# A change to a kernel

A Trainium2 kernel in Tile. Each change is traced through the code before it is run; then its result is given, and at the end why.

## The inputs

From the reference program:

~~~python
kernel_name = 'mk_pixart_seq_d2_seqx_r4_0e4c78'
~~~

The reference program's inputs, by name, type and shape:

~~~text
x: float32 [4, 512, 256]
cond_1024: float32 [4, 256]
ctx_1024: float32 [4, 64, 256]
mask_BxS2_bf0: bool [4, 64]
L0_xcond_ada_w: float32 [256, 1536]
L0_xcond_ada_b: float32 [1536]
L0_xcond_qkv_w: float32 [256, 768]
L0_xcond_qkv_b: float32 [768]
L0_xcond_sa_proj_w: float32 [256, 256]
L0_xcond_sa_proj_b: float32 [256]
L0_xcond_q_w: float32 [256, 256]
L0_xcond_q_b: float32 [256]
L0_xcond_kv_w: float32 [256, 512]
L0_xcond_kv_b: float32 [512]
L0_xcond_ca_proj_w: float32 [256, 256]
L0_xcond_ca_proj_b: float32 [256]
L0_xcond_fc1_w: float32 [256, 1024]
L0_xcond_fc1_b: float32 [1024]
L0_xcond_fc2_w: float32 [1024, 256]
L0_xcond_fc2_b: float32 [256]
L1_xcond_W_mod: float32 [256, 1536]
L1_xcond_b_mod: float32 [1536]
L1_xcond_W_qkv: float32 [256, 768]
L1_xcond_b_qkv: float32 [768]
L1_xcond_W_proj: float32 [256, 256]
L1_xcond_b_proj: float32 [256]
L1_xcond_W_qc: float32 [256, 256]
L1_xcond_b_qc: float32 [256]
L1_xcond_W_kvc: float32 [256, 512]
L1_xcond_b_kvc: float32 [512]
L1_xcond_W_cproj: float32 [256, 256]
L1_xcond_b_cproj: float32 [256]
L1_xcond_W_mlp1: float32 [256, 1024]
L1_xcond_b_mlp1: float32 [1024]
L1_xcond_W_mlp2: float32 [1024, 256]
L1_xcond_b_mlp2: float32 [256]
~~~

## The kernel

This version passes the check below. Lines that stand in the diff are not repeated here, as marked.

~~~python
from contextlib import ExitStack, nullcontext
import concourse.bass as bass
import concourse.tile as tile
from concourse import mybir
from concourse.masks import make_identity
from concourse._compat import with_exitstack
F32 = mybir.dt.float32
F32R = mybir.dt.float32r
I32 = mybir.dt.int32
AF = mybir.ActivationFunctionType
ALU = mybir.AluOpType
AX = mybir.AxisListType
PSUM = bass.MemoryType.PSUM
B, N, D, S, DF = 4, 512, 256, 64, 1024
NT = N // 128
EPS = 1e-6
SCALE = 0.25
BIG = 1e30
def rowb(ap, n=128):
    return ap.unsqueeze(0).broadcast_to([n, ap.shape[-1]])
def raw(ap):
    return ap.bitcast(F32)
class Stream:
    def __init__(self, gen, ahead=None):
        self.gen, self.used, self.done, self.ahead = gen, 0.0, False, ahead
    def step(self):
        try:
            with self.ahead() if self.ahead else nullcontext():
                self.used += next(self.gen) or 1.0
        except StopIteration:
            self.done = True
def side_by_side(*streams):
    live = [[s, s.used, q, r] for s, q, r in streams if not s.done]
    while live:
        e = min(live, key=lambda e: (e[0].used - e[1]) / (e[2] * e[3]))
        s, start, quota, _ = e
        if s.used - start >= quota - 1e-6:
            live.remove(e)
            continue
        s.step()
        if s.done:
            live.remove(e)
def run(gen):
    for _ in gen:
        pass
@with_exitstack
def tile_pixart2(ctx: ExitStack, tc: tile.TileContext, a: dict, out: bass.AP):
    nc = tc.nc
    pe, dve, act, pool, sp = nc.tensor, nc.vector, nc.scalar, nc.gpsimd, nc.sync
    const = ctx.enter_context(tc.tile_pool(name="const", bufs=1))
    wts = ctx.enter_context(tc.tile_pool(name="wts", bufs=1))
    work = ctx.enter_context(tc.tile_pool(name="work", bufs=2))
    psum = ctx.enter_context(tc.tile_pool(name="psum", bufs=2, space=PSUM))
    dram = ctx.enter_context(tc.tile_pool(name="dram", bufs=2, space=bass.MemoryType.DRAM))
    def bank(name, tag):
        return psum.tile([128, 512], F32, name=name, tag=tag, bufs=2 if tag in ("S", "ST") else 1)
# ... lines 57 to 64 stand in the diff
    condT = const.tile([128, 2, B], F32, name="condT")
    siluT = const.tile([128, 2, B], F32, name="siluT")
    one1 = const.tile([1, 128], F32R, name="one1")
    keep = const.tile([128, B], F32, name="keep")
    pair = const.tile([128, 32], F32, name="pair")
    pool.memset(pair, 0.0)
    for u in range(2):
        pool.memset(pair[64 * u:64 * u + 64, 16 * u:16 * u + 16], 1.0)
    mrow = const.tile([1, B * S], F32R, name="mrow")
    Qs = [const.tile([128, 2, 512], F32R, name=f"Qs{i}") for i in range(NQ)]
    Ks = [const.tile([128, 2, 512], F32R, name=f"Ks{i}") for i in range(NQ)]
    Kd = [dram.tile([128, 2, 2, B * S], F32, name=f"Kd{l}", bufs=1) for l in range(2)]
    Vd = [dram.tile([B, 128, 8, 32], F32, name=f"Vd{l}", bufs=1) for l in range(2)]
    L0 = dict(pre="L0_xcond_", mod="ada_w", modb="ada_b", qkv="qkv_w", qkvb="qkv_b", sp="sa_proj_w", spb="sa_proj_b",
              q="q_w", qb="q_b", kv="kv_w", kvb="kv_b", cp="ca_proj_w", cpb="ca_proj_b",
              f1="fc1_w", f1b="fc1_b", f2="fc2_w", f2b="fc2_b", lnctx=False, mask=True, gelu=AF.Gelu)
    L1 = dict(pre="L1_xcond_", mod="W_mod", modb="b_mod", qkv="W_qkv", qkvb="b_qkv", sp="W_proj", spb="b_proj",
              q="W_qc", qb="b_qc", kv="W_kvc", kvb="b_kvc", cp="W_cproj", cpb="b_cproj",
              f1="W_mlp1", f1b="b_mlp1", f2="W_mlp2", f2b="b_mlp2", lnctx=True, mask=False, gelu=AF.Gelu_apprx_tanh)
    LAY = (L0, L1)
    def inp(l, k):
        return a[LAY[l]["pre"] + LAY[l][k]]
    latest = []
    def split_into(wh, wl, src, ncol, nm, tag):
        nk = wh.shape[1]
        if ncol <= 256:
            pieces = [(slice(c, c + 2), slice(0, ncol)) for c in range(0, nk, 2)]
        else:
            pieces = [(slice(c, c + 1), slice(f, min(ncol, f + 512))) for f in range(0, ncol, 512) for c in range(nk)]
        for i, (cs, fs) in enumerate(pieces):
            shape = [cs.stop - cs.start, fs.stop - fs.start]
            stg = work.tile([128] + shape, F32, name=f"stg{nm}{i}", tag=tag, bufs=TB[tag])
            sp.dma_start(out=stg, in_=src[:, cs, fs])
            dve.tensor_copy(wh[:, cs, fs], stg)
            pool.tensor_tensor(wl[:, cs, fs], stg, raw(wh[:, cs, fs]), ALU.subtract)
            yield
    def load_split(l, key, nk, ncol, tag):
        wh = wts.tile([128, nk, ncol], F32R, name=f"{key}H{l}", tag=f"{key}H")
        wl = wts.tile([128, nk, ncol], F32R, name=f"{key}L{l}", tag=f"{key}L")
        W[l][key] = wh, wl
        yield from split_into(wh, wl, inp(l, key).rearrange("(c p) f -> p c f", p=128), ncol, f"{key}{l}", tag)
    def load_cols(l, key, n):
        t = wts.tile([128, n], F32, name=f"{key}c{l}", tag=f"{key}c")
        sp.dma_start(out=t, in_=inp(l, key).rearrange("(j p) -> p j", p=128))
        return t
    def load_row(l, key, lo, hi):
        t = wts.tile([128, hi - lo], F32, name=f"{key}r{l}", tag=f"{key}r")
        sp.dma_start(out=t, in_=rowb(inp(l, key)[lo:hi]))
        return t
    W = [dict(m={}), dict(m={})]
    def load_qkv(l, tag):
        W[l]["qkvbc"] = load_cols(l, "qkvb", 6)
# ... lines 117 to 123 stand in the diff
        yield from load_split(l, "q", 2, D, tag)
    def load_cp(l, tag):
        W[l]["cpbr"] = load_row(l, "cpb", 0, D)
        yield from load_split(l, "cp", 2, D, tag)
    def load_f1(l, tag):
# ... lines 129 to 135 stand in the diff
        for i, ((lh, ll), (rh, rl)) in enumerate(zip(lhs, rhs)):
            pe.matmul(out=out, lhsT=lh, rhs=rh, start=start and i == 0, stop=False)
            pe.matmul(out=out, lhsT=lh, rhs=rl, start=False, stop=False)
            pe.matmul(out=out, lhsT=ll, rhs=rh, start=False, stop=stop and i == n - 1)
    def tchunks(T, lo, hi):
        return [(T[:, 0, c, lo:hi], T[:, 1, c, lo:hi]) for c in range(2)]
    def wchunks(w, lo, hi):
        return [(w[0][:, c, lo:hi], w[1][:, c, lo:hi]) for c in range(w[0].shape[1])]
    def mod_cols(l, names):
        w = inp(l, "mod").rearrange("(c p) f -> p c f", p=128)
        m = W[l]["m"]
        if "mb" not in m:
            m["mb"] = load_cols(l, "modb", 12)
        mb = m["mb"]
        for name in names:
            i = dict(sh_a=0, s1_a=1, sh_m=3, s1_m=4)[name]
            wt = work.tile([128, 2, 256], F32, name=f"mw{l}{i}", tag="g1", bufs=TB["g1"])
            sp.dma_start(out=wt, in_=w[:, :, i * 256:(i + 1) * 256])
            t = wts.tile([128, 2, B], F32, name=f"{name}{l}", tag=f"{name}{l}")
            ps = bank(f"modp{l}{i}", "h1")
            for j in range(2):
                for c in range(2):
                    pe.matmul(out=ps[:, j * 4:j * 4 + 4], lhsT=wt[:, c, j * 128:(j + 1) * 128], rhs=siluT[:, c, :],
                              start=c == 0, stop=c == 1)
            for j in range(2):
                if name[1] == "1":
                    dve.tensor_scalar(t[:, j, :], ps[:, j * 4:j * 4 + 4], mb[:, 2 * i + j:2 * i + j + 1], 1.0, ALU.add, ALU.add)
                else:
                    dve.tensor_scalar(t[:, j, :], ps[:, j * 4:j * 4 + 4], mb[:, 2 * i + j:2 * i + j + 1], None, ALU.add)
            m[name] = t
# ... lines 166 to 172 stand in the diff
            for c in range(2):
# ... lines 174 to 182 stand in the diff
        st = work.tile([128, n, 6], F32, name=f"st{nm}", tag="st" + tg)
        mv = work.tile([128, n, 2], F32, name=f"mv{nm}", tag="mv" + tg)
        for t in range(n):
            dve.bn_stats(st[:, t, :], xt[:, t, :])
            dve.bn_aggr(mv[:, t, :], st[:, t, :])
        ve = work.tile([128, n], F32, name=f"ve{nm}", tag="ve" + tg)
        pool.tensor_scalar(ve, mv[:, :, 1], EPS, None, ALU.add)
        rs = work.tile([128, n], F32, name=f"rs{nm}", tag="rs" + tg)
        pool.tensor_tensor(rs, ve, mhalf[:, 0:n], ALU.pow)
        for t in range(n):
            dve.tensor_scalar(out[:, t, :], xt[:, t, :], mv[:, t, 0:1], rs[:, t:t + 1], ALU.subtract, ALU.mult)
    def turn2(ps, rows):
        for c in range(2):
            for t in range(2):
                pe.transpose(ps[:, c * 256 + t * 128:c * 256 + (t + 1) * 128], rows[:, t, c * 128:(c + 1) * 128], ident)
        return ps.rearrange("p (c n) -> p c n", c=2)
    def parts(H, L, y, lo=pool):
        dve.tensor_copy(H, y)
        lo.tensor_tensor(L, y, raw(H), ALU.subtract)
    def modulated(T, at, pt, b, sh, s1, nm, tag, lo=pool):
        y = work.tile([128, 2, 256], F32, name=f"y{nm}", tag=tag, bufs=TB[tag])
        for c in range(2):
            act.activation(y[:, c, :], pt[:, c, :], AF.Identity, bias=sh[:, c, b:b + 1], scale=s1[:, c, b:b + 1])
# ... lines 206 to 212 stand in the diff
            return bank(name, tags[nb[0] % len(tags)])
        l, b, nm = job.l, job.b, f"a{job.n}"
        m = W[l]["m"]
        w, bc = W[l]["qkv"], W[l]["qkvbc"]
        T = work.tile([128, 2, 2, 512], F32R, name=f"T{nm}", tag="T", bufs=1)
        for hf in range(2):
            xn = work.tile([128, 2, D], F32, name=f"xn{nm}{hf}", tag="xp", bufs=TB["xp"])
            ln_rows(xn, x[b][:, 2 * hf:2 * hf + 2, :], 2, f"{nm}{hf}", "p")
            yield 1
            pt = turn2(pbank(f"lnp{nm}{hf}"), xn)
            modulated(T, hf * 256, pt, b, m["sh_a"], m["s1_a"], f"{nm}{hf}", "xp", lo)
            yield 1
        job.qd = dram.tile([256, 3, 512], F32R, name=f"qd{job.n}", tag="qd", bufs=4)
        job.kd = dram.tile([256, 3, 512], F32R, name=f"kd{job.n}", tag="kd", bufs=4)
        Tc = tchunks(T, 0, 512)
        for j in range(2):
            for k, dst in ((0, job.qd), (2, job.kd)):
                un = f"{'qk'[k // 2]}{nm}{j}"
                ps = pbank(f"pr{un}")
                prods(ps, wchunks(w, (k + j) * 128, (k + j + 1) * 128), Tc)
                y = work.tile([128, 512], F32, name=f"y{un}", tag="xp", bufs=TB["xp"])
                act.activation(y, ps, AF.Identity, bias=bc[:, k + j:k + j + 1])
                cmp = work.tile([128, 2, 512], F32R, name=f"cmp{un}", tag="cmp", bufs=NC)
                parts(cmp[:, 0, :], cmp[:, 1, :], y, lo)
                put_rows(dst, cmp, j, k == 0)
                yield 6
        for t2 in range(2):
            ps = pbank(f"vp{nm}{t2}")
            for i in range(2):
                t = 2 * t2 + i
                prods(ps[:, i * 256:(i + 1) * 256], tchunks(T, t * 128, (t + 1) * 128), wchunks(w, 512, 768))
            for i in range(2):
                if 1 < job.n < B:
                    v = work.tile([128, 16, 17], F32, name=f"V{nm}{2 * t2 + i}", tag="xp", bufs=TB["xp"])
                else:
                    v = work.tile([128, 16, 17], F32, name=f"V{nm}{2 * t2 + i}", tag="V", bufs=8)
                pool.memset(v[:, :, 16:17], 1.0)
                r = lambda ap: ap.rearrange("p (h d) -> p h d", d=16)
                dve.tensor_tensor(v[:, :, 0:16], r(ps[:, i * 256:(i + 1) * 256]), r(W[l]["bv"]), ALU.add)
                if 1 < job.n < B:
                    vd = dram.tile([128, 16 * 17], F32, name=f"Vs{nm}{2 * t2 + i}", bufs=1)
                    sp.dma_start(out=vd, in_=v.rearrange("p h d -> p (h d)"))
                    v = vd
                job.V.append(v)
            yield 6
    def put_rows(dst, cmp, j, is_q):
        d = dst[128 * j:128 * j + 128]
        if is_q:
            sp.dma_start(out=raw(d[:, 0:2, :]), in_=raw(cmp))
            sp.dma_start(out=raw(d[:, 2, :]), in_=raw(cmp[:, 0, :]))
        else:
            sp.dma_start(out=raw(d[:, 0:2, :]), in_=raw(cmp[:, 0, :]).unsqueeze(1).broadcast_to([128, 2, 512]))
            sp.dma_start(out=raw(d[:, 2, :]), in_=raw(cmp[:, 1, :]))
    def stack(job, qd):
        n = (4 * job.n + qd) % NQ
        for dst, src in ((Qs[n], job.qd), (Ks[n], job.kd)):
            v = src.rearrange("(q i p r) g n -> q p (r g) i n", q=4, i=2, p=2)
            for par in range(2):
                ins = sp.dma_start(out=raw(dst[64 * par:64 * par + 48, :, :]), in_=raw(v[qd, par])).ins
        latest[:] = [ins]
        job.QK[qd] = (Qs[n], Ks[n])
    def self_pass1(job, qd):
        nm = f"s{job.n}_{qd}"
        Q, K = job.QK[qd]
        mx = work.tile([128, 16], F32, name=f"mx{nm}", tag="mx")
        for i in range(2):
            for qt in range(4):
                for par in range(2):
                    r = 64 * par
                    s = bank(f"S{nm}{i}{par}{qt}", "S")
                    pe.matmul(out=s, lhsT=Q[r:r + 62, i, qt * 128:(qt + 1) * 128], rhs=K[r:r + 62, i, :], start=True, stop=True)
                    k = par * 8 + i * 4 + qt
                    dve.tensor_reduce(mx[:, k:k + 1], s, AX.X, ALU.max, negate=True)
                    yield 1
        mhl = work.tile([128, 2, 2, 8], F32R, name=f"mhl{nm}", tag="mhl")
        mp = mx.rearrange("p (r k) -> p r k", r=2)
        dve.tensor_copy(mhl[:, :, 0, :], mp)
        dve.tensor_tensor(mhl[:, :, 1, :], mp, raw(mhl[:, :, 0, :]), ALU.subtract)
        pm = bank(f"pm{nm}", "S")
        pe.transpose(pm[0:32, 0:128], raw(mhl).rearrange("p r u k -> p (r u k)"), ident)
        mr = work.tile([32, 128], F32R, name=f"mr{nm}", tag="mr", bufs=1)
        act.copy(mr, pm[0:32, 0:128])
        for par in range(2):
            r = 64 * par + 62
            ins = sp.dma_start(out=raw(Q[r:r + 2, :, :]), in_=raw(mr[16 * par:16 * par + 16, :])).ins
        latest[:] = [ins]
        yield 1
    def self_pass2(job, qd):
        nm = f"t{job.n}_{qd}"
        Q, K = job.QK[qd]
        for kt in range(4):
            P = []
            for g in range(4):
                i, par = g // 2, g % 2
                r = 64 * par
                st = bank(f"ST{nm}{kt}{g}", "ST")
                pe.matmul(out=st, lhsT=K[r:r + 64, i, kt * 128:(kt + 1) * 128], rhs=Q[r:r + 64, i, :], start=True, stop=True)
                p = work.tile([128, 512], F32, name=f"P{nm}{kt}{g}", tag="P", bufs=NP)
                e = act.activation(p, st, AF.Exp, scale=SCALE).ins
                P.append(p)
                yield 1
            for g in range(4):
                mm = pe.matmul(out=pv[32 * g:32 * g + 17, :], lhsT=job.V[kt][:, 4 * qd + g, :], rhs=P[g], start=kt == 0, stop=kt == 3).ins
                if g == 0:
                    tc.add_manual_dep(mm, e.name, mybir.DependencyInfo(mybir.DependencyClass.Sync, mybir.DependencyReason.DATA),
                                      reason="side by side")
            yield 4
        oraw = work.tile([128, 512], F32, name=f"or{nm}", tag="oraw", bufs=1)
        act.copy(oraw, pv)
        pt = bank(f"op{nm}", "ST")
        for qt in range(4):
            pe.transpose(pt[:, qt * 128:(qt + 1) * 128], oraw[:, qt * 128:(qt + 1) * 128], ident)
        rl = work.tile([128, 4, 4, 1], F32, name=f"rl{nm}", tag="rl")
        lv = pt.rearrange("p (t g c) -> p t g c", t=4, g=4)
        dve.reciprocal(rl, lv[:, :, :, 16:17])
        ov = job.otok.rearrange("p t (q g d) -> p t q g d", q=4, g=4)
# ... lines 329 to 450 stand in the diff
                yield 2
            if i >= 1:
                turn(units[i - 1])
                yield 1
# ... lines 455 to 477 stand in the diff
            for i in range(2):
# ... lines 479 to 502 stand in the diff
        kt = work.tile([128, 2, 2, 512], F32R, name=f"kvT{l}", tag="G", bufs=1)
# ... lines 504 to 510 stand in the diff
        cv = a["ctx_1024"].rearrange("(i b) s d -> i b s d", b=2)
        for i in range(2):
            for bb in range(2):
# ... lines 514 to 520 stand in the diff
            pd = pt[:, c, :].rearrange("p (b s) -> p b s", b=B)
            for u in range(2):
                act.copy(Td[:, 0, c, :, u, :], pd)
                dve.tensor_tensor(Td[:, 1, c, :, u, :], pd, raw(Td[:, 0, c, :, u, :]), ALU.subtract)
        yield
        tk = [(Td[:, 0, c, :, 0, :], Td[:, 1, c, :, 0, :]) for c in range(2)]
        for j in range(2):
            ps = bank(f"kcp{nm}{j}", "h0")[:, 0:256]
            prods(ps, wchunks(kvw, j * 128, (j + 1) * 128), tk)
            y = work.tile([128, 2, 256], F32, name=f"kcy{nm}{j}", tag="g0", bufs=TB["g0"])
            act.activation(y[:, 0, :], ps, AF.Identity, bias=kvbc[:, j:j + 1])
            kc = work.tile([128, 2, 256], F32R, name=f"kcs{nm}{j}", tag="kc", bufs=1)
            parts(kc[:, 0, :], kc[:, 1, :], y[:, 0, :])
            sp.dma_start(out=Kd[l][:, j], in_=raw(kc))
            yield
        for b in range(B):
            ps = bank(f"vcp{nm}{b}", "h0")
            prods(ps[:, 0:256], [(T[:, 0, c, b * 128:(b + 1) * 128], T[:, 1, c, b * 128:(b + 1) * 128]) for c in range(2)],
                  wchunks(kvw, 256, 512))
            vt = work.tile([128, 8, 32], F32, name=f"vt{nm}{b}", tag="Vc", bufs=1)
            pool.memset(vt, 0.0)
            r = lambda ap: ap.rearrange("p (i u d) -> p i u d", u=2, d=16)
            for u in range(2):
                us = slice(64 * u, 64 * u + 64)
                dve.tensor_tensor(vt[us, :, 16 * u:16 * u + 16], r(ps[us, 0:256])[:, :, u, :], r(bvc[us])[:, :, u, :], ALU.add)
            sp.dma_start(out=Vd[l][b], in_=vt)
            yield
    sp.dma_start(out=x[0], in_=a["x"][0].rearrange("(t p) d -> p t d", p=128))
    for c in range(2):
        sp.dma_start(out=condT[:, c, :], in_=a["cond_1024"][:, c * 128:(c + 1) * 128].rearrange("b p -> p b"))
    act.activation(siluT, condT, AF.Silu)
# ... lines 552 to 558 stand in the diff
    for t, e in zip(Qs + Ks, [dve, dve, pool] * 2):
        e.memset(raw(t), 0.0)
    dve.memset(pv, 0.0)
# ... lines 562 to 568 stand in the diff
    mc = const.tile([128, B], I32, name="mc")
# ... lines 570 to 582 stand in the diff
            sp.dma_start(out=x[b], in_=a["x"][b].rearrange("(t p) d -> p t d", p=128))
            yield
        yield from mod_rows(0)
        yield from load_sp(0, "g1")
        yield from cross_prep(0)
        yield from load_q(0, "g1")
        yield from load_cp(0, "g1")
        yield from mod_cols(0, ("sh_m", "s1_m"))
        yield from load_f1(0, "g1")
        yield from load_f2(0, "g1")
# ... lines 593 to 609 stand in the diff
            beside.append((Stream(prepare(), None), QZ))
        if n == 0:
            early = (c for k in range(1, B) for c in pre(jobs[k], PTAGS))
            beside.append((Stream(early, lead(PP, n)), QE))
        elif n + 1 < B:
            for t in range(4):
                v = work.tile([128, 16, 17], F32, name=f"V{n + 1}_{t}", tag="V", bufs=8)
                sp.dma_start(out=v.rearrange("p h d -> p (h d)"), in_=jobs[n + 1].V[t])
                jobs[n + 1].V[t] = v
        elif n + 1 < NJ:
# ... lines 620 to 648 stand in the diff
def kernel(**inputs):
    import numpy as _np
    import concourse.bacc as _bacc
    import concourse.tile as _tile
    from concourse import mybir as _mybir
    from concourse.bass_utils import run_bass_kernel_spmd as _run
    nc = _bacc.Bacc("TRN2", target_bir_lowering=False, num_devices=1)
    arrays, args = {}, {}
    for name, v in inputs.items():
        v = _np.ascontiguousarray(v)
        if v.dtype.kind == "b":
            wide = _np.zeros(v.shape + (4,), _np.uint8)
            wide[..., 0] = v.view(_np.uint8)
            v = wide.view(_np.int32)[..., 0]
        arrays[f"in_{name}_dram"] = v
        args[name] = nc.dram_tensor(f"in_{name}_dram", v.shape, _mybir.dt.from_np(v.dtype), kind="ExternalInput").ap()
    outs = []
    for i, (shape, dtype) in enumerate(_OUTS):
        dt = _mybir.dt.from_np(_np.dtype(dtype))
        outs.append(nc.dram_tensor(f"out_{i}_dram", shape, dt, kind="ExternalOutput").ap())
    with _tile.TileContext(nc, schedule_with_timeline_sim=True) as tc:
        tile_pixart2(tc, args, outs[0])
    r = _run(nc, [arrays], core_ids=[0])
    return r.results[0]["out_0_dram"]
~~~

## The check

Each version is built for the chip and then run in the instruction-level simulator with its race detector on. The run must end, and the outputs must be finite and agree with the reference within bounds. A version can fail by a data race, a semaphore race, a deadlock, NaN or inf, wrong values, a read of memory that it has not written, or a refusal by the build. The simulator fills memory that was never written with NaN and refuses most reads of bytes that still belong to an earlier tile. Tile gives a tile its slot at its first write; tiles of one tag take their slots in the order in which the code first writes them, while other ready work may be reordered; a deadlock over slots is found when the kernel is built.

## Change 1, to the kernel above

~~~diff
--- before.py
+++ after.py
@@ -57,8 +57,7 @@
     pv = bank("pv", "pv")
     ident = const.tile([128, 128], F32, name="ident")
     make_identity(nc, ident)
-    blk = const.tile([128, 8], F32, name="blk")
-    dve.tensor_reduce(blk, ident.rearrange("p (h r) -> p h r", h=8), AX.X, ALU.add)
+    Kb = const.tile([128, 2, 2, 512], F32R, name="Kb")
     mhalf = const.tile([128, 4], F32, name="mhalf")
     pool.memset(mhalf, -0.5)
     x = [const.tile([128, NT, D], F32, name=f"x{b}") for b in range(B)]
@@ -117,7 +116,6 @@
         W[l]["bv"] = load_row(l, "qkvb", 512, 768)
         yield from load_split(l, "qkv", 2, 768, tag)
     def load_sp(l, tag):
-        W[l]["spbr"] = load_row(l, "spb", 0, D)
         yield from load_split(l, "sp", 2, D, tag)
     def load_q(l, tag):
         W[l]["qbc"] = load_cols(l, "qb", 2)
@@ -129,7 +127,6 @@
         W[l]["f1bc"] = load_cols(l, "f1b", 8)
         yield from load_split(l, "f1", 2, DF, tag)
     def load_f2(l, tag):
-        W[l]["f2br"] = load_row(l, "f2b", 0, D)
         yield from load_split(l, "f2", 8, D, tag)
     def prods(out, lhs, rhs, start=True, stop=True):
         n = len(lhs)
@@ -166,7 +163,7 @@
             yield
     def mod_rows(l):
         w = inp(l, "mod").rearrange("(c p) f -> p c f", p=128)
-        for name, i in (("g_a", 2), ("g_m", 5)):
+        for name, i, bias in (("g_a", 2, "spb"), ("g_m", 5, "f2b")):
             wt = work.tile([128, 2, 256], F32, name=f"mw{l}{i}", tag="g1", bufs=TB["g1"])
             sp.dma_start(out=wt, in_=w[:, :, i * 256:(i + 1) * 256])
             ps = bank(f"modp{l}{i}", "h1")
@@ -174,9 +171,11 @@
                 pe.matmul(out=ps[0:B, 0:256], lhsT=siluT[:, c, :], rhs=wt[:, c, :], start=c == 0, stop=c == 1)
             bt = work.tile([B, 2, 256], F32, name=f"mgb{l}{i}", tag="g1", bufs=TB["g1"])
             sp.dma_start(out=bt[:, 0, :], in_=rowb(inp(l, "modb")[i * 256:(i + 1) * 256], B))
-            dve.tensor_tensor(bt[:, 1, :], ps[0:B, 0:256], bt[:, 0, :], ALU.add)
-            gd = dram.tile([B, 256], F32, name=f"{name}d{l}", tag=f"{name}d{l}", bufs=1)
-            sp.dma_start(out=gd, in_=bt[:, 1, :])
+            sp.dma_start(out=bt[:, 1, :], in_=rowb(inp(l, bias), B))
+            dve.tensor_tensor(bt[:, 0, :], ps[0:B, 0:256], bt[:, 0, :], ALU.add)
+            dve.tensor_tensor(bt[:, 1, :], bt[:, 0, :], bt[:, 1, :], ALU.mult)
+            gd = dram.tile([B, 512], F32, name=f"{name}d{l}", tag=f"{name}d{l}", bufs=1)
+            sp.dma_start(out=gd, in_=bt.rearrange("b u d -> b (u d)"))
             W[l]["m"][name] = gd
             yield
     def ln_rows(out, xt, n, nm, tg):
@@ -206,7 +205,7 @@
         parts(T[:, 0, :, at:at + 256], T[:, 1, :, at:at + 256], y, lo)
     class Job:
         pass
-    def pre(job, tags=("mq",), lo=pool):
+    def pre(job, tags=("h0",), lo=pool):
         nb = [0]
         def pbank(name):
             nb[0] += 1
@@ -329,122 +328,134 @@
         dve.tensor_tensor(ov[:, :, qd], lv[:, :, :, 0:16], rl.broadcast_to([128, 4, 4, 16]), ALU.mult)
         yield 1
     def gate_row(l, name, b, nm):
-        g = work.tile([128, D], F32, name=f"{name}{nm}", tag=name, bufs=1)
-        sp.dma_start(out=g, in_=W[l]["m"][name][b:b + 1, :].broadcast_to([128, D]))
+        g = work.tile([128, 2, D], F32, name=f"{name}{nm}", tag=name, bufs=1)
+        sp.dma_start(out=g.rearrange("p u d -> p (u d)"), in_=W[l]["m"][name][b:b + 1, :].broadcast_to([128, 2 * D]))
         return g
     def cross_keys(job):
         l, b, nm = job.l, job.b, f"x{job.n}"
-        kc = work.tile([128, 2, 2, 1, S], F32, name=f"kc{nm}", tag="kc", bufs=1)
-        sp.dma_start(out=kc[:, :, :, 0, :], in_=Kd[l][:, :, :, b * S:(b + 1) * S])
+        for g in range(8):
+            rows = slice(16 * g, 16 * g + 16)
+            sp.dma_start(out=raw(Kb[rows, :, :, S * g:S * (g + 1)]), in_=Kd[l][rows, :, :, b * S:(b + 1) * S])
         job.Vc = work.tile([128, 8, 32], F32, name=f"Vc{nm}", tag="Vc", bufs=1)
         sp.dma_start(out=job.Vc, in_=Vd[l][b])
-        job.Kb = work.tile([128, 2, 2, 512], F32R, name=f"Kb{nm}", tag="Kb", bufs=1)
-        for j in range(2):
-            for h in range(2):
-                pool.tensor_tensor(job.Kb[:, j, h].rearrange("p (g k) -> p g k", g=8), kc[:, j, h].broadcast_to([128, 8, S]),
-                                   blk.unsqueeze(2).broadcast_to([128, 8, S]), ALU.mult)
-    def post(job, hf, tags):
-        l, b, nm = job.l, job.b, f"p{job.n}_{hf}_"
-        w, m = W[l], W[l]["m"]
-        sx = x[b][:, 2 * hf:2 * hf + 2, :]
-        g, nb = f"g{hf}", [0]
-        def hbank(name):
-            nb[0] += 1
-            return bank(name, tags[nb[0] % len(tags)])
-        def new_T(un):
-            return work.tile([128, 2, 2, 256], F32R, name=f"T{un}{nm}", tag=f"T{hf}", bufs=1)
-        def tmp(un, shape=(2, 256)):
-            return work.tile([128] + list(shape), F32, name=f"{un}{nm}", tag=g, bufs=TB[g])
-        def next_weights(load):
-            if l == 0 and b == B - 1:
+    class Half:
+        def __init__(self, job, hf, lane, nm):
+            self.tags, self.g, self.tT, self.bT, self.tO = lane
+            self.job, self.hf, self.nm, self.nb = job, hf, f"{nm}{job.n}_{hf}_", 0
+            self.sx = x[job.b][:, 2 * hf:2 * hf + 2, :]
+        def bank(self, name):
+            self.nb += 1
+            return bank(f"{name}{self.nm}", self.tags[self.nb % len(self.tags)])
+        def T(self, un):
+            return work.tile([128, 2, 2, 256], F32R, name=f"T{un}{self.nm}", tag=self.tT, bufs=self.bT)
+        def tmp(self, un, shape=(2, 256)):
+            return work.tile([128] + list(shape), F32, name=f"{un}{self.nm}", tag=self.g, bufs=TB[self.g])
+        def next_weights(self, load):
+            job = self.job
+            if job.l == 0 and job.b == B - 1:
                 job.used[load] = job.used.get(load, 0) + 1
                 if job.used[load] == 2:
-                    run(load(1, g))
-        def rows_T(rows, un):
-            T = new_T(un)
-            pt = turn2(hbank(f"tp{un}{nm}"), rows)
+                    run(load(1, self.g))
+        def rows_T(self, rows, un):
+            T = self.T(un)
+            pt = turn2(self.bank(f"tp{un}"), rows)
             act.copy(T[:, 0], pt)
             dve.tensor_tensor(T[:, 1], pt, raw(T[:, 0]), ALU.subtract)
             return T
-        def project(T, wk, un):
-            ps = hbank(f"{un}{nm}")
+        def project(self, T, wk, un):
+            ps = self.bank(un)
             for i in range(2):
                 prods(ps[:, i * 256:(i + 1) * 256], tchunks(T, i * 128, (i + 1) * 128), wchunks(wk, 0, D))
             return ps.rearrange("p (t d) -> p t d", t=2)
-        def add_gated(ps, bias, gate, un):
-            t = tmp(f"gt{un}")
-            dve.tensor_tensor(t, ps, bias.unsqueeze(1).broadcast_to([128, 2, D]), ALU.add)
-            pool.tensor_tensor(t, t, gate.unsqueeze(1).broadcast_to([128, 2, D]), ALU.mult)
-            pool.tensor_tensor(sx, sx, t, ALU.add)
+        def gate(self, name):
+            g = gate_row(self.job.l, name, self.job.b, self.nm)
+            pool.tensor_tensor(self.sx, self.sx, g[:, 1:2, :].broadcast_to([128, 2, D]), ALU.add)
+            return g[:, 0:1, :].broadcast_to([128, 2, D])
+        def add_gated(self, ps, gate, un):
+            t = self.tmp(f"gt{un}")
+            dve.tensor_tensor(t, ps, gate, ALU.mult)
+            for i in range(2):
+                fast(self.job).tensor_tensor(self.sx[:, i, :], self.sx[:, i, :], t[:, i, :], ALU.add)
+    def fast(job):
+        return dve if job.n == NJ - 1 else pool
+    def stage_a(job, hf, lane, laneq):
+        o, oq = Half(job, hf, lane, "p"), Half(job, hf, laneq, "p")
+        l, b, nm, w, sx = job.l, job.b, o.nm, W[job.l], o.sx
+        gate = o.gate("g_a")
+        T = o.rows_T(job.otok[:, 2 * hf:2 * hf + 2, :], "o")
+        yield 1
+        o.add_gated(o.project(T, w["sp"], "sp"), gate, "a")
+        yield 3
+        o.next_weights(load_sp)
         if hf == 0:
-            job.g_a = gate_row(l, "g_a", b, nm)
             cross_keys(job)
-        T = rows_T(job.otok[:, 2 * hf:2 * hf + 2, :], "o")
-        yield 1
-        add_gated(project(T, w["sp"], "sp"), w["spbr"], job.g_a, "a")
-        yield 3
-        next_weights(load_sp)
-        xn = tmp("xc")
-        ln_rows(xn, sx, 2, f"c{nm}", g)
-        yield 1
-        T = rows_T(xn, "c")
+        xn = o.tmp("xc")
+        ln_rows(xn, sx, 2, f"c{nm}", o.g)
+        yield 1
+        T = o.rows_T(xn, "c")
         pool.tensor_tensor(sx, sx, w["cpbr"].unsqueeze(1).broadcast_to([128, 2, D]), ALU.add)
         yield 1
-        ps = hbank(f"qc{nm}").rearrange("p (j n) -> p j n", j=2)
-        y = tmp("yq")
+        ps = o.bank("qc").rearrange("p (j n) -> p j n", j=2)
+        y = o.tmp("yq")
         for j in range(2):
             prods(ps[:, j, :], wchunks(w["q"], j * 128, (j + 1) * 128), tchunks(T, 0, 256))
         for j in range(2):
             act.activation(y[:, j, :], ps[:, j, :], AF.Identity, bias=w["qbc"][:, j:j + 1])
-        Q = work.tile([128, 2, 2, 256], F32R, name=f"Q{nm}", tag=f"T{hf}", bufs=1)
-        parts(Q[:, 0], Q[:, 1], y)
+        job.Q[hf] = Q = oq.T("q")
+        parts(Q[:, 0], Q[:, 1], y, fast(job))
+        o.next_weights(load_q)
+        job.done["a", hf] = True
         yield 3
-        next_weights(load_q)
-        oT = work.tile([128, 2, 256], F32, name=f"oT{nm}", tag=f"oT{hf}", bufs=1)
+    def stage_b(job, hf, lane):
+        while ("a", hf) not in job.done:
+            lanes["a"].step()
+        o = Half(job, hf, lane, "p")
+        l, b, nm, w, sx, Q = job.l, job.b, o.nm, W[job.l], o.sx, job.Q[hf]
+        oT = work.tile([128, 2, 256], F32, name=f"oT{nm}", tag=o.tO, bufs=1)
         units = [(qt, j) for qt in range(2) for j in range(2)]
         E, Pt = {}, {}
         def scores(u):
             qt, j = u
             un = f"{nm}{qt}{j}"
-            s = hbank(f"cS{un}")
+            s = o.bank(f"cS{qt}{j}")
             qh, ql = (Q[:, h, j, qt * 128:(qt + 1) * 128] for h in range(2))
             masked = LAY[l]["mask"]
             sv = s.rearrange("p (h k) -> p h k", h=8)
-            pe.matmul(out=s, lhsT=qh, rhs=job.Kb[:, j, 0], start=True, stop=False)
-            pe.matmul(out=s, lhsT=qh, rhs=job.Kb[:, j, 1], start=False, stop=False)
-            pe.matmul(out=s, lhsT=ql, rhs=job.Kb[:, j, 0], start=False, stop=not masked)
+            pe.matmul(out=s, lhsT=qh, rhs=Kb[:, j, 0], start=True, stop=False)
+            pe.matmul(out=s, lhsT=qh, rhs=Kb[:, j, 1], start=False, stop=False)
+            pe.matmul(out=s, lhsT=ql, rhs=Kb[:, j, 0], start=False, stop=not masked)
             if masked:
                 pe.matmul(out=sv, lhsT=one1, rhs=mrow[:, b * S:(b + 1) * S].unsqueeze(1).broadcast_to([1, 8, S]),
                           start=False, stop=True)
-            mx = work.tile([128, 8], F32, name=f"mxx{un}", tag="mx" + g)
+            mx = work.tile([128, 8], F32, name=f"mxx{un}", tag="mx" + o.g)
             dve.tensor_reduce(mx, sv, AX.X, ALU.max)
-            e = tmp(f"E{un}", (8, S))
+            e = o.tmp(f"E{qt}{j}", (8, S))
             dve.tensor_tensor(e, sv, mx.unsqueeze(2).broadcast_to([128, 8, S]), ALU.subtract)
             act.activation(e, e, AF.Exp, scale=SCALE)
             E[u] = e
         def turn(u):
             un = f"{nm}{u[0]}{u[1]}"
             ef = E.pop(u).rearrange("p h k -> p (h k)")
-            pt = hbank(f"cT{un}")
+            pt = o.bank(f"cT{u[0]}{u[1]}")
             for i in range(4):
                 pe.transpose(pt[:, i * 128:(i + 1) * 128], ef[:, i * 128:(i + 1) * 128], ident)
-            p = tmp(f"cP{un}", (512,))
+            p = o.tmp(f"cP{u[0]}{u[1]}", (512,))
             if LAY[l]["mask"]:
                 act.mul(p, pt, keep[:, b:b + 1])
             else:
                 act.copy(p, pt)
             Pt[u] = p
         def values(qt):
-            o = hbank(f"cO{nm}{qt}").rearrange("p (v j n) -> p v j n", v=2, j=2)
+            ov = o.bank(f"cO{qt}").rearrange("p (v j n) -> p v j n", v=2, j=2)
             for j in range(2):
                 p = Pt.pop((qt, j))
                 for v in range(2):
                     for i in range(4):
-                        pe.matmul(out=o[32 * i:32 * i + 32, v, j, :], lhsT=pair if v else job.Vc[:, 4 * j + i, :],
+                        pe.matmul(out=ov[32 * i:32 * i + 32, v, j, :], lhsT=pair if v else job.Vc[:, 4 * j + i, :],
                                   rhs=p[:, i * 128:(i + 1) * 128], start=True, stop=True)
             rl = work.tile([128, 2, 128], F32, name=f"rlx{nm}{qt}", tag="rlx", bufs=1)
-            dve.reciprocal(rl, o[:, 1])
-            dve.tensor_tensor(oT[:, :, qt * 128:(qt + 1) * 128], o[:, 0], rl, ALU.mult)
+            dve.reciprocal(rl, ov[:, 1])
+            dve.tensor_tensor(oT[:, :, qt * 128:(qt + 1) * 128], ov[:, 0], rl, ALU.mult)
         for i in range(len(units) + 1):
             if i < len(units):
                 scores(units[i])
@@ -455,23 +466,28 @@
                 if i % 2 == 0:
                     values(units[i - 1][0])
                     yield 2
-        T = new_T("x")
-        parts(T[:, 0], T[:, 1], oT)
-        yield 1
-        dve.tensor_tensor(sx, project(T, w["cp"], "cp"), sx, ALU.add)
+        T = o.T("x")
+        parts(T[:, 0], T[:, 1], oT, fast(job))
+        yield 1
+        dve.tensor_tensor(sx, o.project(T, w["cp"], "cp"), sx, ALU.add)
+        o.next_weights(load_cp)
+        job.done["b", hf] = True
         yield 3
-        next_weights(load_cp)
-        if hf == 0:
-            job.g_m = gate_row(l, "g_m", b, nm)
-        xn = tmp("xm")
-        ln_rows(xn, sx, 2, f"m{nm}", g)
-        yield 1
-        T = new_T("m")
-        modulated(T, 0, turn2(hbank(f"tpm{nm}"), xn), b, m["sh_m"], m["s1_m"], f"m{nm}", g)
-        yield 1
-        G = work.tile([128, 8, 256], F32, name=f"G{nm}", tag="T" if hf else "G", bufs=1)
+    def stage_c(job, hf, lane):
+        while ("b", hf) not in job.done:
+            lanes["b"].step()
+        o = Half(job, hf, lane, "b")
+        l, b, nm, w, m = job.l, job.b, o.nm, W[job.l], W[job.l]["m"]
+        xn = o.tmp("xm")
+        ln_rows(xn, o.sx, 2, f"m{nm}", o.g)
+        gate = o.gate("g_m")
+        yield 1
+        T = o.T("m")
+        modulated(T, 0, turn2(o.bank("tpm"), xn), b, m["sh_m"], m["s1_m"], f"m{nm}", o.g, fast(job))
+        yield 1
+        G = work.tile([128, 8, 256], F32, name=f"G{nm}", tag=o.tO, bufs=1)
         for f2 in range(4):
-            ps = hbank(f"f1{nm}{f2}")
+            ps = o.bank(f"f1{f2}")
             for i in range(2):
                 f = 2 * f2 + i
                 prods(ps[:, i * 256:(i + 1) * 256], wchunks(w["f1"], f * 128, (f + 1) * 128), tchunks(T, 0, 256))
@@ -479,24 +495,24 @@
                 f = 2 * f2 + i
                 act.activation(G[:, f, :], ps[:, i * 256:(i + 1) * 256], AF.Identity, bias=w["f1bc"][:, f:f + 1])
             yield 3
-        next_weights(load_f1)
+        o.next_weights(load_f1)
         act.activation(G, G, LAY[l]["gelu"])
-        ps = hbank(f"f2{nm}")
+        ps = o.bank("f2")
         for f2 in range(4):
             fs = slice(2 * f2, 2 * f2 + 2)
-            H = work.tile([128, 2, 256], F32R, name=f"H{nm}{f2}", tag=f"H{hf}", bufs=HB)
-            L = work.tile([128, 2, 256], F32R, name=f"L{nm}{f2}", tag=f"L{hf}", bufs=HB)
-            parts(H, L, G[:, fs, :], dve if f2 in FD else pool)
+            H = work.tile([128, 2, 256], F32R, name=f"H{nm}{f2}", tag="H", bufs=HB)
+            L = work.tile([128, 2, 256], F32R, name=f"L{nm}{f2}", tag="L", bufs=HB)
+            parts(H, L, G[:, fs, :], dve if f2 in FD else fast(job))
             for i in range(2):
                 prods(ps[:, i * 256:(i + 1) * 256],
                       [(H[:, u, i * 128:(i + 1) * 128], L[:, u, i * 128:(i + 1) * 128]) for u in range(2)],
                       [(w["f2"][0][:, 2 * f2 + u, :], w["f2"][1][:, 2 * f2 + u, :]) for u in range(2)],
                       start=f2 == 0 and i == 0, stop=f2 == 3 and i == 1)
             yield 3
-        add_gated(ps.rearrange("p (t d) -> p t d", t=2), w["f2br"], job.g_m, "m")
+        o.add_gated(ps.rearrange("p (t d) -> p t d", t=2), gate, "m")
         if l == 1:
-            sp.dma_start(out=out[b].rearrange("(t p) d -> p t d", p=128)[:, 2 * hf:2 * hf + 2, :], in_=sx)
-        next_weights(load_f2)
+            sp.dma_start(out=out[b].rearrange("(t p) d -> p t d", p=128)[:, 2 * hf:2 * hf + 2, :], in_=o.sx)
+        o.next_weights(load_f2)
         yield 1
     def cross_prep(l):
         nm = f"k{l}"
@@ -504,7 +520,7 @@
         kvw = (kt[:, 0], kt[:, 1])
         yield from split_into(kt[:, 0], kt[:, 1], inp(l, "kv").rearrange("(c p) f -> p c f", p=128), 512, f"kv{l}", "g0")
         kvbc = load_cols(l, "kvb", 4)
-        bvc = work.tile([128, D], F32, name=f"bvc{l}", tag="oT0", bufs=1)
+        bvc = work.tile([128, D], F32, name=f"bvc{l}", tag="oT", bufs=1)
         sp.dma_start(out=bvc, in_=rowb(inp(l, "kvb")[256:512]))
         yield
         ct = work.tile([128, 2, D], F32, name=f"ctx{l}", tag="g0", bufs=TB["g0"])
@@ -514,7 +530,7 @@
                 sp.dma_start(out=ct[64 * bb:64 * bb + 64, i, :], in_=cv[i, bb])
         if LAY[l]["lnctx"]:
             ln_rows(ct, ct, 2, nm, "g0")
-        T = work.tile([128, 2, 2, 512], F32R, name=f"T{nm}", tag="Kb", bufs=1)
+        T = Kb
         Td = T.rearrange("p h c (b u s) -> p h c b u s", b=B, u=2)
         pt = turn2(bank(f"ctp{nm}", "h0"), ct)
         for c in range(2):
@@ -552,7 +568,7 @@
     run(mod_cols(0, ("sh_a", "s1_a")))
     run(load_qkv(0, "g0"))
     sp.dma_start(out=x[1], in_=a["x"][1].rearrange("(t p) d -> p t d", p=128))
-    ones = work.tile([2, 8, 128], F32R, name="ones", tag="otok", bufs=1)
+    ones = work.tile([2, 8, 128], F32R, name="ones", tag="otok", bufs=2)
     pool.memset(raw(ones), 1.0)
     pool.memset(raw(one1), 1.0)
     o2 = raw(ones).rearrange("p a b -> p (a b)").rearrange("p (i n) -> p i n", i=2)
@@ -562,7 +578,7 @@
     for t in Ks:
         for par in range(2):
             sp.dma_start(out=raw(t[64 * par + 62:64 * par + 64, :, :]), in_=o2)
-    mu = work.tile([1, B * S], I32, name="mu", tag="oT1", bufs=1)
+    mu = work.tile([1, B * S], I32, name="mu", tag="oT", bufs=1)
     msk = a["mask_BxS2_bf0"]
     sp.dma_start(out=mu, in_=msk.rearrange("b s -> (b s)").unsqueeze(0))
     pool.tensor_scalar(mrow, mu, -BIG, None, ALU.mult)
@@ -570,13 +586,12 @@
     for u in range(2):
         sp.dma_start(out=mc[64 * u:64 * u + 64, :], in_=msk.rearrange("b s -> s b"))
     pool.tensor_scalar(keep, mc, -1.0, 1.0, ALU.mult, ALU.add)
-    jobs = []
+    jobs, NJ = [], 2 * B
     for n in range(2 * B):
         j = Job()
         j.n, j.l, j.b = n, n // B, n % B
-        j.V, j.QK, j.used = [], {}, {}
+        j.V, j.QK, j.used, j.Q, j.done = [], {}, {}, {}, {}
         jobs.append(j)
-    NJ = len(jobs)
     NS = 4 * NJ
     def prepare():
         for b in range(2, B):
@@ -593,17 +608,26 @@
         yield from mod_cols(1, ("sh_a", "s1_a", "sh_m", "s1_m"))
         yield from mod_rows(1)
         yield from cross_prep(1)
+        pool.memset(raw(Kb), 0.0)
     def lead(p, n):
         o = p[n] if isinstance(p, (list, tuple)) else p
         return (lambda: tc.high_priority(offset=o)) if o else None
     def quad(s):
         return jobs[s // 4], s % 4
-    run(pre(jobs[0], ["mq", "S", "ST"], dve))
+    run(pre(jobs[0], ["h0", "S", "ST"], dve))
     stack(jobs[0], 0)
     stack(jobs[0], 1)
     first = Stream((c for s in range(NS) for c in self_pass1(*quad(s))), lead(P1, 0))
     while first.used < 17 + AHEAD:
         first.step()
+    halves = [(j, k) for j in jobs for k in range(2)][:-1]
+    lanes = dict(a=Stream(c for j, k in halves for c in stage_a(j, k, LA, LB)),
+                 b=Stream(c for j, k in halves for c in stage_b(j, k, LB)),
+                 c=Stream(c for j, k in halves for c in stage_c(j, k, LC)))
+    def due(n, f):
+        h = 2 * (n - 1)
+        db, dc = (DB, DC) if n < NJ - 1 else (DB + (DB7 - DB) * f, DC + (DC7 - DC) * f)
+        return dict(a=9 * (h + min(2, 2 * f * SA)), b=20 * (h + 2 * f - db), c=27 * (h + 2 * f - dc))
     for n in range(NJ + 1):
         beside = []
         if n == 0:
@@ -620,29 +644,35 @@
             if n + 1 == B:
                 run(load_qkv(1, "xp"))
             beside.append((Stream(pre(jobs[n + 1]), lead(PP, n)), QP))
-        if n >= 1:
-            end = n == NJ
-            beside.append((Stream(post(jobs[n - 1], 0, TAIL[0] if end else ["h0"]), lead(PH, n)), QH))
-            beside.append((Stream(post(jobs[n - 1], 1, TAIL[1] if end else ["h1"]), lead(PH, n)), QH))
         if n == NJ:
-            side_by_side(*[(st, 1e9, 1.0) for st, _ in beside])
+            last = jobs[-1]
+            t = Stream(c for g in (stage_a(last, 1, LA2, LB2), stage_b(last, 1, LB2), stage_c(last, 1, LC2)) for c in g)
+            LA[0][:], LB[0][:], LC[0][:] = TA, TB_, TC
+            side_by_side((t, 1e9, 1.0), *[(st, 1e9, r) for st, r in zip(lanes.values(), RT)])
             break
         job = jobs[n]
-        job.otok = work.tile([128, NT, D], F32, name=f"ot{n}", tag="otok", bufs=1)
+        job.otok = work.tile([128, NT, D], F32, name=f"ot{n}", tag="otok", bufs=2)
         for u in range(4):
             s = 4 * n + u
             steps = [(Stream(self_pass2(job, u), lead(P2, n)), 33.0, 1.0)]
             if s + 2 < NS:
                 stack(*quad(s + 2))
             steps.append((first, 17.0, 1.0))
+            if n >= 1:
+                to = due(n, (u + 1) / 4)
+                steps += [(st, to[k] - st.used, 1.0) for k, st in lanes.items() if to[k] > st.used]
             side_by_side(*steps, *[(st, q / 4 if u < 3 else 1e9, q / 4e9 if u == 3 else 1.0) for st, q in beside])
-TB = dict(g0=3, g1=3, xp=3)
-TAIL = (["h0", "mq", "S"], ["h1", "ST"])
-NQ, NP, HB, NC = 3, 4, 2, 1
+TB = dict(g0=2, gb=3, g1=2, xp=3)
+LA, LB, LC = (["h0"], "g0", "Ta", 1, None), (["h2"], "gb", "Q", 2, "oT"), (["h1"], "g1", "Tc", 1, "G")
+LA2, LB2, LC2 = (["h0", "ST"], "xp", "cmp", 1, None), (["h0", "ST"], "xp", "Q", 2, "kc"), (["h0", "ST"], "xp", "cmp", 1, "T")
+TA, TB_, TC = ["h0", "S"], ["h2", "S"], ["h1", "S"]
+RT = (1.0, 1.0, 1.0)
+SA, DB, DC, DB7, DC7 = 1.0, 0.6, 1.4, 0.3, 0.8
+NQ, NP, HB, NC = 3, 4, 1, 1
 FD = (1, 3)
 P1, P2, PP, PH = 0, 0, 0, 0
-QP, QH, QE, QZ = 80.0, 50.0, 200.0, 80.0
-PTAGS = ("mq",)
+QP, QE, QZ = 80.0, 200.0, 80.0
+PTAGS = ("h0",)
 AHEAD = 0
 _INS = None
 _OUTS = [((4, 512, 256), "float32")]
~~~

### Trace

1. Hunks in order.
- `blk` goes; `Kb`, 8192 bytes per partition, becomes a const tile.
- `spbr` and `f2br` loads go.
- `mod_rows` stores gate and gate*bias, `gd` [B,512].
- `pre` defaults to bank "h0".
- `gate_row` returns [128,2,D]; `cross_keys` does eight block DMAs into `Kb`.
- `post` becomes `Half` with stages a, b, c; tags Ta, Q(2), Tc, oT, G, H, L, g0/gb/g1.
- `cross_prep` uses `Kb` as scratch, `bvc` moves to "oT".
- `ones` and `otok` get bufs=2; `mu` moves to "oT".
- `prepare` ends with `pool.memset(raw(Kb), 0.0)`.
- The loop drives lanes by `due`; a tail stream `t` takes the last half; bank "h2" replaces "mq".

2. Bias algebra. Was g*(proj+bias) kept? `bt[:, 0, :]` becomes g, `bt[:, 1, :]` becomes g*bias, and `rearrange("b u d -> b (u d)")` puts g first. `gate` adds `g[:, 1:2, :]` to `sx`, and `add_gated` adds proj*`g[:, 0:1, :]`. In stage_c the add follows `ln_rows(xn, o.sx...)`, so the norm sees the old `sx`. In stage_a the norm comes after both adds. DVE takes one PSUM input and one SBUF input; Pool sees SBUF only. Values agree.

3. `Kb` contents. The old product kept partition p only in block p//16. The new DMA writes `Kb[rows, :, :, S*g:S*(g+1)]` with rows 16g..16g+15, the same blocks. Who writes the zeros? Both `cross_prep` calls fill `Kb` with context, then the memset clears it. `prepare` is appended under n==0 and its u=3 quota is 1e9, so the memset is traced before any lane step at n=1. Later jobs overwrite exactly the same blocks, so the zeros stay.

4. Can `cross_keys` of the next job be traced before the old job's last `scores`? Yields: stage_a 1+3+1+1+3=9; stage_b 8+4+4+1+3=20, with the last scores ending at 12 and the last values at 16; stage_c 1+1+12+12+1=27.
Middle trip n=5, h=8, u=0: a starts at 72 with target 76.5; b starts at 148, which is 8 into half 7, with target 158. `cross_keys` runs when a has done 4 of 4.5, fraction 0.889. b moves 10, 12, 13, 14, 16, 17 inside its half, fractions 0.2, 0.4, 0.5, 0.6, 0.8, 0.9. `min` picks a at 0.889 only after b reaches 17. Both the `Kb` and `job.Vc` reads are already traced, so Tile orders the overwrite behind them.
At n=1 there is no earlier half. At n=7, db is 0.525 at u=0, b's quota is 11.5, and b must pass about 18.2: safe.

5. Tail. b ends n=7 at 20*13.7=274, 14 into half 13; its last `values` is still untraced. All lanes restart at fraction 0: t to 1, a to 1, b to 16 local (values traced), then t to 4, a to 4, and only the next a step runs `cross_keys`. Old `Vc` reads come first. `t` reaches its scores after 9 units, behind the a lane's key load at 4, so `job.Vc` exists.

6. Names across layers. Stage_a of job 4 reads `w["cpbr"]`, set by `load_cp(1)` in stage_b(3,1). In n=5's u=0, a stops at 5, just before that read. b needs 10 units: 17 gives only 9, so it takes the step to 20, which runs `load_cp` before its yield. The entry exists by u=1. `sp` and `q` load within the a lane, `f1` and `f2` within the c lane, each on the second half's call.

7. Does `pre(jobs[n+1])` read finished x? Job 4's `pre` is at n=3; at the end of n=2, c has 27*2.6, so halves 0 and 1 are complete. Each later job shifts by two halves with the same 0.6 margin.

8. Slots. Tag Q: q(h) is dead before x(h) is written, and at most q(h+1) lives beside it; at the tail q(14), q(15), then x(14) after q(14)'s scores. Two slots suffice. gb: E and P need three, since P1 takes E1's slot once its transposes end. g0 and g1 hold at most two.
Single-buffer `g_a` at the tail: t writes g_a(15) first, then a asks for g_a(14), which waits for t's `add_gated`. That depends on t's own T in "cmp", bank h0 and g_a(15), none held by half 14. `g_m`: c takes it near 25 units and t asks at 29; t's gate add waits for c's end, while t's H/L matmuls need only its G and its h0 bank, so c's later H slots still free. No cycle forms.

9. Banks: S2, ST2, pv, h0, h1, h2 make eight. h0 is shared by `pre` and lane a, but each bank is drained inside one step. The long-held f2 bank has nb=6, so index 0: h1 for c, h0 for t after lane a has ended. A visible "mq" use does not remain.

10. Space. Changes in bytes: T tags +8192, oT -2048, H/L -12288, g tags +2048, otok +4096, rows -2048, gates +2048, `blk` -32, xp statistics +320; net +288. In total: const 51488, weights 59840, work 99328 large plus 1920 small; 212576. The Trainium skill's SBUF page gives 224 KiB less 16 KiB, 212992, so 416 bytes remain for builder constants, whose size the code does not show. Tight, but it fits what is visible.

11. Lanes calling `lanes["a"].step()` from b, and b from c, never re-enter a running generator; the flag is set before the last yield. b halts a at its own half, so it cannot drag a into the next job's keys. `fast` and `lanes` are closures bound before the first step, and each lane has five fields. Reused tags keep the same sizes: "cmp" 4096, "T" 8192, "kc" 2048.

12. Weighing. No certain fault was met. The riskiest new access is the overwrite of the single `Kb` by `cross_keys`; it is closed by `h + 2 * f - db` with the fraction rule in `side_by_side`, which traces the old half's scores first. Residual risk is the thin space margin and the tail's single-slot gates. The forecast is a pass.

Verdict before the run: it passes the check (chance of passing: 79 in 100).

### Result

The version deadlocked.

~~~text
DeadlockException: Deadlock detected!
Tile g_ap7_0__11602 (needed by I-11603, InstDMACopy from kernel.py::332) is waiting for a slot of tag 'g_a' of pool 'work' (bufs=1); all of that tag's slots are held by g_ap7_1__11591.
Tile g_mb7_0__12046 (needed by I-12047, InstDMACopy from kernel.py::332) is waiting for a slot of tag 'g_m' of pool 'work' (bufs=1); all of that tag's slots are held by g_mb6_1__11516.
If the tiles on a line above must be live at the same time, raise bufs= for their tag or give some of them another tag.
  line 699, in kernel: with _tile.TileContext(nc, schedule_with_timeline_sim=True) as tc:
~~~

## Trying a fix

Line one: `g_ap7_0` waits for the slot of `g_ap7_1`, the gate of `t`. Entering its half 13, `stage_c` drags b to 280, not step 5's 274. In the tail `t` and a each step once, then b's first step enters `stage_b` of half 14 and drags a through `stage_a`. So project(14) writes "h0" before project(15). Project(15) waits for that bank's reader, which needs `g_ap7_0`; `g_ap7_1` is freed only by project(15)'s reader. Line two follows: `g_mb7_0` waits for `g_mb6_1`, while c's later "S" bank of half 13 is queued behind a's blocked "tpc" bank. The change's `side_by_side((t, 1e9, 1.0), ...)` set it off. Half 14 must use both before `t` claims either; listing `t` last does this, whereas a second `g_a` slot costs 2048 bytes.

~~~diff
--- before.py
+++ after.py
@@ -649,5 +649,5 @@
             t = Stream(c for g in (stage_a(last, 1, LA2, LB2), stage_b(last, 1, LB2), stage_c(last, 1, LC2)) for c in g)
             LA[0][:], LB[0][:], LC[0][:] = TA, TB_, TC
-            side_by_side((t, 1e9, 1.0), *[(st, 1e9, r) for st, r in zip(lanes.values(), RT)])
+            side_by_side(*[(st, 1e9, r) for st, r in zip(lanes.values(), RT)], (t, 1e9, 1.0))
             break
         job = jobs[n]
~~~

Ties go to the first stream listed, so a takes one step, b drags it to the end of half 14, and only then does `t` write its gate. Neither "g_a" nor "h0" then crosses. "Q" still holds two tiles at most. `g_m` of half 15 comes at `t`'s 29, after c's near 19, and nothing of half 14 needs it. No bytes are added, but the earlier 416-byte margin and the numbers remain unproved. Chance of passing: 80 in 100.

The patched version passed the check.

The pass bears out the order read from line one: with half 14's gate and "h0" product traced before `t`'s, no cycle is left. It does not test the account of line two alone, and the version was not run on a chip. The patch removes the cycle and gives up `t`'s place ahead of the lanes. "Half 14 must use both before `t` claims either" is too strong: a separate gate tag for `t` would also break the cycle. `gate_row` is that place.

## Why change 1 failed

The rule stands under "The check": tiles of one tag are first written in the order in which the code writes them, so two streams that share two single-slot tags, and cannot let go of one before they have used the other, must take them in the same order. Before the change no such pair existed in the tail: `TAIL` gave the two halves disjoint banks, and `job.g_a` was loaded once per job, by the half with `hf == 0`, for both.

On a chip. The build stops while the instructions are being ordered, so no program exists and nothing reaches a chip.

The trace in hindsight. Step 5 went wrong. It put b at "20*13.7=274, 14 into half 13" and let the tail run on to "t to 4, a to 4". It took `due` as the lane's real position and ignored the drag by c, whose target of 356.4 exceeds 13*27=351.

Step 8 built on that order: "none held by half 14" and "No cycle forms" never asked which half's `project` takes h0 first. It noted that t holds `g_a` and needs h0, which is half of the cycle. Its "c takes it near 25 units" is off as well: c steps from 356 to 359 at n=7, so half 14 begins for c 19 units into the tail.

Step 9's "each bank is drained inside one step" holds in the order of tracing, but the drain can run only if that step's gate can load. Step 11 saw that b can step a, but only cleared re-entry and the next job's keys, not the effect on slot order. The patched version keeps the drag and the shared tags, and only starts `t` after each lane's first step.

To carry over. When streams can step one another through a `while ... not in job.done` loop, replay the real positions including those forced steps. For every pair of tags that two streams share with too few slots for both, where a tile of one tag cannot be released before a tile of the other is used, check that both are taken in the same stream order.
